# A change to a kernel

A Trainium2 kernel in raw Bass. Each change is traced through the code before it is run; then its result is given, and at the end why.

## The inputs

From the reference program:

~~~python
kernel_name = 'mk_flamingo_gated_d1_seqx_r4_635fb9'
~~~

The reference program's inputs, by name, type and shape:

~~~text
x: float32 [32, 128, 512]
ctx_512: float32 [32, 128, 128]
g_xattn: float32 [1]
g_ffn: float32 [1]
L0_xattn_Wq: float32 [2048, 512]
L0_xattn_w_kc_q: float32 [16, 128, 384]
L0_xattn_w_kc_kv: float32 [16, 128, 128]
L0_xattn_W_qr: float32 [16, 384, 64]
L0_xattn_W_kr: float32 [16, 128, 64]
L0_xattn_Wo: float32 [512, 2048]
L0_ffn_router: float32 [512, 8]
L0_ffn_w_up_gate: float32 [8, 512, 704]
L0_ffn_w_down: float32 [8, 352, 512]
L0_ffn_shared_w_up_gate: float32 [512, 2816]
L0_ffn_shared_w_down: float32 [1408, 512]
~~~

## The kernel

This version passes the check below. Parts that the changes do not touch are left out, as marked.

~~~python
from contextlib import ExitStack
import concourse.bass as bass
from concourse import mybir
F32 = mybir.dt.float32
BF16 = mybir.dt.bfloat16
I32 = mybir.dt.int32
F16 = mybir.dt.float16
ALU = mybir.AluOpType
ACT = mybir.ActivationFunctionType
AX = mybir.AxisListType
P = 128
NB = 32
S = 128
D = 512
KT = D // P
H = 16
R = 64
DQ = 384
NPAIR = H // 2
UPB = 4
NU = NB * UPB
NG = NB // 2
# ... lines 23 to 25 left out
E = 8
I = 352
CAP = 1280
J = 1408
JT = J // P
# ... lines 31 to 33 left out
IW = [P, P, I - 2 * P]
XW = KT * 2 * I + IT * D
XPIECE = XW // 4
TPX = CAP // P
NS = E * TPX
IP = IT * P
TOKEN_MID = NB * S // 2
HI, LO = 0, 1
PASSES = ((HI, HI), (HI, LO), (LO, HI))
# ... lines 43 to 49 stand in the diff
        def sem(name):
            return ctx.enter_context(nc.semaphore(name))
        def bank(name):
# ... lines 53 to 56 left out
        def words(n):
            at = taken[0]
            taken[0] += (n + 7) // 8 * 8
            assert taken[0] <= ARENA, taken[0]
# ... lines 61 to 67 stand in the diff
        gate_sb = words(2)
        tanh_sb = words(2)
        route_sb = words(2 * P + E + P)
# ... lines 71 to 73 left out
        logits = words(NB * E).rearrange("p (b e) -> p b e", e=E)
# ... lines 75 to 85 left out
        k_region = words(2 * NPAIR * 512)
# ... lines 87 to 111 left out
        pT = [halves(k_region[:, 5120 + i * 512:5632 + i * 512]).rearrange("p (l n) -> p l n", l=2) for i in range(4)]
# ... lines 113 to 115 left out
        x_ln = words(2 * D).rearrange("p (b n) -> p b n", b=2)
        xn1_rows = [halves(words(D)).rearrange("p (l n) -> p l n", l=2) for _ in range(2)]
        x1_region = words(2 * D)
        x1 = [r[:, i * D:(i + 1) * D] for r in (x1_region, k_region[:, 7168:8192]) for i in range(2)]
# ... lines 120 to 126 stand in the diff
        shifted = words(4)
        rstd = words(4)
        newton = words(4)
        work_region = arena[:, work_at:taken[0]]
        stage = words(2 * H * (D // 2 + 32))
# ... lines 132 to 150 left out
        def reuse(n, r=1):
            at = used[r]
# ... lines 153 to 161 left out
        either = reuse(8 * D)
# ... lines 163 to 184 left out
        o_bank = [bank("o0"), bank("o1")]
        p_bank = bank("p_bank")
        m_bank = bank("m_bank")
# ... lines 188 to 199 left out
        const_in, table_in = sem("const_in"), sem("table_in")
# ... lines 201 to 213 left out
        xn2_out = [sem("xn2_out0"), sem("xn2_out1")]
        scored, maxed, exped, inverted, normed = (sem("scored"), sem("maxed"), sem("exped"), sem("inverted"),
                                                  sem("normed"))
        share_hi, share_lo, pT_in = sem("share_hi"), sem("share_lo"), [sem(f"pT_in{i}") for i in range(4)]
        ct_mm, ct_hi, ct_lo = sem("ct_mm"), sem("ct_hi"), sem("ct_lo")
        o_mm, x1_done = sem("o_mm"), sem("x1_done")
        pr_mm, pr_hi, pr_lo = sem("pr_mm"), sem("pr_hi"), sem("pr_lo")
        xn2_rest, xn2_mid, xn2_lo = sem("xn2_rest"), sem("xn2_mid"), sem("xn2_lo")
        xT2_in, router_split = sem("xT2_in"), sem("router_split")
        xn1_hi, xn1_lo = sem("xn1_hi"), sem("xn1_lo")
        xT1_in = [sem("xT1_in0"), sem("xT1_in1")]
        lg_mm, lg_up, xn2_hi = sem("lg_mm"), sem("lg_up"), sem("xn2_hi")
        stat1, stat2 = sem("stat1"), sem("stat2")
        rsqrt_step, xn1_ready, xn2_ready = sem("rsqrt_step"), sem("xn1_ready"), sem("xn2_ready")
# ... lines 228 to 243 left out
        turn_begun, pad_zero = sem("turn_begun"), sem("pad_zero")
# ... lines 245 to 250 left out
        def wait(eng, s, c, per, it):
            if it is None:
                if c > 0:
                    eng.wait_ge(s, c)
            else:
                assert c > 0
                eng.wait_ge(s, it * per + c)
        def at(c, per, it):
            return c if it is None else it * per + c
        def run_steps(eng, step, last=LAST_STEP):
            for k in range(-12, LOOP_STEP):
                step(k, None)
            with eng.Fori(0, LOOPS) as it:
                for k in range(LOOP_STEP, LOOP_STEP + BODY):
                    step(k, it)
            for k in range(LOOP_STEP + BODY * LOOPS, last + 1):
                step(k, None)
        def within(i, n):
            return 0 <= i < n
# ... lines 270 to 279 left out
        def run_experts(eng, step, first=0, last=NS + 3):
# ... lines 281 to 295 left out
        def _(sp):
            def step(k, it):
                m = k % 8
                u = k + 3
                if within(u, NU):
                    wait(sp, share_lo, u + 1, 16, it)
                    if it is not None:
                        sp.sem_inc(turn_begun, 1)
                    sp.dma_start_transpose(pT[u % 4].rearrange("p l (h n) -> p (l h) n", h=4),
                                           share[u % 2].rearrange("p l n -> p (l n)")).then_inc(pT_in[u % 4], 16)
                if m == 1:
                    g = (k + 23) // 8
                    if within(g, NG):
                        wait(sp, ropeT_step, 5 * g, 10, it)
                        sp.dma_start(kvT_raw, kv_t[at(g, 2, it)]).then_inc(kvt_in, 16)
                if m == 5:
                    g = (k + 11) // 8
                    if within(g, NG):
                        wait(sp, ropeN_step, 6 * g, 12, it)
                        sp.dma_start(kvN_raw, kv_n[at(g, 2, it)]).then_inc(kvn_in, 16)
                if k % 4 == 0 and within(k // 4 - 1, NB):
                    b = k // 4 - 1
                    wait(sp, x1_done, b + 1, 4, it)
                    sp.dma_start(x1_d[at(b, 4, it)], x1[b % 4]).then_inc(x1_out[b % 2], 16)
                if m == 3:
                    g = k // 8 + 2
                    if within(g, NG):
                        for s in range(2):
                            wait(sp, xn1_lo, 2 * g + s + 1, 4, it)
                            if it is not None:
                                sp.sem_inc(turn_begun, 1)
# ... lines 327 to 329 left out
                if m == 4:
                    g = k // 8 + 3
# ... lines 332 to 361 stand in the diff
            def load_xs(g, it, parts=range(4)):
                for i in parts:
                    sp.dma_start_transpose(xs[g % 2].rearrange("p l t n -> p (l t) n")[:, :, i * S:(i + 1) * S],
                                           xn2_g[at(g, 2, it), i * S:(i + 1) * S]).then_inc(xs_in[g % 2], 16)
            wo_h = Wo_t.rearrange("(h k) n -> h k n", h=H)
            def load_m(h):
                wait(sp, mf_lo, h - 3, 0, None)
                sp.dma_start(mf_ring[:, h % 4, 0:D], wo_h[h]).then_inc(wo_in[h % 4], 16)
                sp.dma_start(mf_ring[:, h % 4, D:], w_kv[h]).then_inc(wo_in[h % 4], 16)
            def load_wsh(n):
                sp.wait_ge(m_mm, H)
                wait(sp, wsh_lo, n - 2, 0, None)
                sp.dma_start(wsh_raw[:, n % 3, :], w_shared[n // 2, :, (n % 2) * PIECE:(n % 2 + 1) * PIECE])\
                    .then_inc(wsh_in[n % 3], 16)
            def load_wx(n, it):
                wait(sp, wx_lo, n - 1, 8, it)
                sp.dma_start(wx_raw[:, n % 2, :], w_x[at(n // 4, 2, it), n % 4]).then_inc(wx_in[n % 2], 16)
            w_x = w_expert.rearrange("e p (r n) -> e r p n", r=4)
            w_qk4 = w_qk.rearrange("(t p) (c n) -> c p t n", t=3, c=4)
            W_qr4 = W_qr.rearrange("(t p) (c n) -> c p t n", t=3, c=4)
# ... lines 382 to 385 left out
            load_a(0)
# ... lines 387 to 393 stand in the diff
            Wq_h = Wq.rearrange("(h k) d -> k h d", h=H)
# ... lines 395 to 397 left out
            sp.dma_start(kr_stage, W_kr).then_inc(kr_in, 16)
            sp.dma_start(route_sb, route_const).then_inc(const_in, 16)
            sp.dma_start(token_sb, token_ids).then_inc(const_in, 16)
            sp.dma_start(gate_sb, gates).then_inc(const_in, 16)
            sp.dma_start(router_sb, router.rearrange("(t p) e -> p t e", t=KT)).then_inc(const_in, 16)
            for h in range(4):
                load_m(h)
            for k in range(-21, -12):
                step(k, None)
            for h in range(4, 8):
                load_m(h)
            run_steps(sp, step, NU - 2)
            sp.wait_ge(scored, NU // 2)
            for p in range(2):
                sp.wait_ge(xn2_out[p], 16 * 2)
# ... lines 413 to 424 stand in the diff
            for t in range(4):
# ... lines 426 to 431 left out
            xrow_v = xrow_d.rearrange("(e c p) d -> e c p d", e=E, p=P)
            def expert_step(k, it):
# ... lines 434 to 437 left out
                if within(i, NS):
                    wait(sp, xg_in[i % 4], 16 * (i // 4 + 1), 80, it)
                    if it is not None:
                        sp.sem_inc(turn_begun, 1)
# ... lines 442 to 444 left out
                if within(i, NS):
                    wait(sp, xo_up, i + 1, 20, it)
                    sp.dma_start(xrow_v[at(i // TPX, 2, it), i % TPX], xo[:, i % 4, :]).then_inc(xo_out[i % 4], 16)
                i = k - 1
                if within(i, NS):
                    wait(sp, xhl, i + 1, 20, it)
                    if it is not None:
                        sp.sem_inc(turn_begun, 1)
# ... lines 453 to 499 left out
        def _(pe):
            def step(k, it):
                m = k % 8
                u = k
                if within(u, NU):
# ... lines 505 to 511 left out
                    for h in range(4):
                        for a, w in PASSES:
                            mm = pe.matmul(o_bank[b % 2][:, :], lhsT=cT[u % 2][:, a, h, :], rhs=M_w[:, w, head_of(hg, h), :],
# ... lines 515 to 519 left out
                if within(u, NU):
# ... lines 521 to 525 left out
                    for n, (a, w) in enumerate(PASSES):
                        mm = pe.matmul(ctx_bank[u % 2][:, :], lhsT=kvN[g % 2][:, a, b % 2, :], rhs=pT[u % 4][:, w, :],
# ... lines 528 to 530 left out
                if within(u, NU) and u % 2 == 0:
# ... lines 532 to 535 left out
                    for i in range(4):
                        mp = 2 * hg + i
                        for n, (a, w) in enumerate(PASSES):
                            for s in range(2):
                                rows = slice(s * R, (s + 1) * R)
                                mm = pe.matmul(score_bank[s][:, i * S:(i + 1) * S], lhsT=qT[g % 2][rows, a, mp, cols],
                                               rhs=kT[g % 2][rows, w, mp, cols], start=(n == 0), stop=(n == 2))
                    mm.then_inc(scored, 1)
                q = k + 12
                if within(q, 8 * NG):
# ... lines 546 to 555 left out
                    for half in range(2):
# ... lines 557 to 559 left out
                        if j % 2 == 0:
                            for n in range(3 * KT):
                                t, (a, w) = n // 3, PASSES[n % 3]
                                mm = pe.matmul(o, lhsT=B_w[:, a, t, cols], rhs=xT1[g % 2][:, w, t, :],
                                               start=(n == 0), stop=(n == 3 * KT - 1))
                        else:
                            for n, (a, w) in enumerate(PASSES):
                                mm = pe.matmul(o, lhsT=Kr_w[:, a, cols], rhs=kvT[g % 2][:, w, :],
                                               start=(n == 0), stop=(n == 2))
                    mm.then_inc(pr_mm, 1)
                if -12 <= k < -4:
                    fuse_m(2 * (k + 12))
# ... lines 572 to 591 stand in the diff
                    pe.wait_ge(b_lo, 5 + h)
                else:
                    pe.wait_ge(m_lo, h - 1)
                for n, (a, w) in enumerate(PASSES):
                    mm = pe.matmul(o_bank[h % 2][:, :], lhsT=mf_w[:, h % 4, a, D:], rhs=mf_w[:, h % 4, w, 0:D],
                                   start=(n == 0), stop=(n == 2))
                mm.then_inc(m_mm, 1)
            for half in range(2):
                for h in range(8):
                    if h % 4 == 0:
                        pe.wait_ge(wa_in[2 * half + h // 4], 32)
                    for t in range(3):
# ... lines 604 to 610 stand in the diff
                half, t = n // KT, n % KT
                if n in (0, 3):
# ... lines 613 to 618 left out
                for h in range(8):
                    for i, (a, w) in enumerate(PASSES):
                        mm = pe.matmul(ab_bank[(n + 2) % 4][:, h * R:(h + 1) * R],
                                       lhsT=Wq_w[half][:, a, h, t * P:(t + 1) * P], rhs=A_w[:, w, 8 * half + h, :],
                                       start=(i == 0), stop=(i == 2))
                mm.then_inc(b_mm, 1)
            pe.wait_ge(const_in, 64)
            def gate_up(v, it, parts=(0, 1)):
                g, m = v // JT, v % JT
                wait(pe, h_mul, v - 1, 22, it)
                if m == 0:
                    wait(pe, xs_in[g % 2], 64 * (g // 2 + 1), 64, it)
                if g == 0:
                    pe.wait_ge(wsh_lo, 2 * (m + 1))
                for c in parts:
                    dst = (gate_bank, up_bank)[c][v % 2]
                    for n in range(3 * KT):
                        t, (a, w) = n // 3, PASSES[n % 3]
                        col = t * 2 * P + c * P
                        mm = pe.matmul(dst[:, :], lhsT=wsh[m][:, a, col:col + P], rhs=xs[g % 2][:, w, t, :],
                                       start=(n == 0), stop=(n == 3 * KT - 1))
                if 1 in parts:
                    mm.then_inc(gu_mm, 1)
            def down(v, it):
                g, m = v // JT, v % JT
                wait(pe, h_lo, v + 1, 22, it)
                for t in range(4):
                    if m == 0 and v > 0:
                        wait(pe, y_done, 4 * g - 3 + t, 8, it)
                    for n, (a, w) in enumerate(PASSES):
                        mm = pe.matmul(acc_bank[t][:, :], lhsT=hsh[v % 2][:, a, t * P:(t + 1) * P],
                                       rhs=wsh[m][:, w, KT * 2 * P:], start=(m == 0 and n == 0),
                                       stop=(m == JT - 1 and n == 2))
                    if v == 8 * JT - 1:
                        mm.then_inc(acc_mm, 1)
                if m == JT - 1 and v < 8 * JT - 1:
                    mm.then_inc(acc_mm, 1)
# ... lines 656 to 671 stand in the diff
                    pe.wait_ge(h_mul, 3)
                    pe.matmul(gate_bank[0][:, 0:N8], lhsT=route_sb[:, 0:P], rhs=mask32, start=True, stop=True)
# ... lines 674 to 677 left out
                if v == 14:
                    pe.wait_ge(h_mul, 13)
                    pe.wait_ge(onehots, 8)
                    for n in range(2 * NB):
                        mm = pe.matmul(gate_bank[0][:, 0:NS], lhsT=low_is[:, n // NB, n % NB, :],
                                       rhs=high_is[:, n // NB, n % NB, :], start=(n == 0), stop=(n == 2 * NB - 1))
# ... lines 684 to 692 stand in the diff
            down(21, None)
            pe.wait_ge(h_mul, 22)
# ... lines 695 to 700 left out
            def expert_gate_up(i, it):
# ... lines 702 to 706 left out
                for c, (banks, done) in enumerate(((gate_bank, xgate_mm), (up_bank, xup_mm))):
                    for n in range(3 * KT):
                        t, (a, w) = n // 3, PASSES[n % 3]
                        col = t * 2 * I + c * I
                        mm = pe.matmul(banks[i % 2][:, 0:I], lhsT=xgT[i % 4][:, a, t, :],
                                       rhs=wx[e % 2][:, w, col:col + I], start=(n == 0), stop=(n == 3 * KT - 1))
                    mm.then_inc(done, 1)
            def expert_down(i, it):
# ... lines 715 to 717 left out
                for j in range(IT):
                    for n, (a, w) in enumerate(PASSES):
                        col = KT * 2 * I + j * D
                        mm = pe.matmul(xd_bank[i % 2][:, :], lhsT=hxT[i % 4][0:IW[j], a, j, :],
                                       rhs=wx[e % 2][0:IW[j], w, col:col + D], start=(j == 0 and n == 0),
                                       stop=(j == IT - 1 and n == 2))
                mm.then_inc(xd_mm, 1)
# ... lines 725 to 738 left out
        def _(act):
            def step(k, it):
                m = k % 8
                u = k + 4
                if within(u, NU):
                    wait(act, normed, u + 1, 16, it)
                    wait(act, pT_in[(u - 2) % 4], 16 * ((u - 2) // 4 + 1), 64, it)
# ... lines 746 to 751 stand in the diff
                    for s in range(2):
                        wait(act, xn1_ready, 2 * g + s + 1, 4, it)
                        act.copy(xn1_rows[s][:, HI, :], x_ln[:, s, :]).then_inc(xn1_hi, 1)
                if k % 2 == 1:
                    exps(k + 6, it)
                u = k + 2
                if within(u, NU):
                    wait(act, ct_mm, u + 1, 16, it)
                    act.copy(cT[u % 2][:, HI].rearrange("p h n -> p (h n)"), ctx_bank[u % 2][:, :]).then_inc(ct_hi, 1)
                if k % 2 == 0:
                    exps(k + 6, it)
                upper_piece(k + 12, it)
                if -12 <= k < -4:
                    for h in (2 * (k + 12), 2 * (k + 12) + 1):
                        act.wait_ge(m_mm, h + 1)
                        act.copy(M_w[:, HI, h, :], o_bank[h % 2][:, :]).then_inc(m_hi, 1)
# ... lines 768 to 785 stand in the diff
                if within(u, NU):
                    wait(act, maxed, u + 1, 16, it)
                    for h in range(4):
                        mm = act.activation(prob[:, u % 4, h, :], score_bank[u % 2][:, h * S:(h + 1) * S], ACT.Exp,
                                            bias=neg_max[:, u % 4, h:h + 1], accum_out=den[:, u % 4, h:h + 1])
                    mm.then_inc(exped, 1)
            def upper_mf(h):
                act.wait_ge(wo_in[h % 4], 32 * (h // 4 + 1))
                wait(act, m_mm, h - 3, 0, None)
                act.copy(mf_w[:, h % 4, HI, :], mf_ring[:, h % 4, :]).then_inc(mf_hi, 1)
# ... lines 796 to 809 left out
            def split_wx(n, it):
# ... lines 811 to 814 left out
                act.copy(wx[e % 2][:, HI, r * XPIECE:(r + 1) * XPIECE], wx_raw[:, n % 2, :]).then_inc(wx_hi, 1)
# ... lines 816 to 819 left out
            def upper_wq(h):
                if h % 4 == 0:
                    act.wait_ge(wq_in[h // 4], 16)
                act.copy(Wq_w[h // 8][:, HI, h % 8, :], Wq_sb[:, h, :]).then_inc(wq_hi, 1)
# ... lines 824 to 840 left out
            act.copy(Kr_w[:, HI, :], kr_stage).then_inc(kr_hi, 1)
            act.wait_ge(const_in, 64)
            act.activation(tanh_sb, gate_sb, ACT.Tanh).then_inc(tanh_done, 1)
            for n in range(4, 8):
                upper_b(n)
# ... lines 846 to 855 stand in the diff
                if v == 4:
                    act.wait_ge(ranked, 1)
                    act.copy(rt_rank, gate_bank[0][:, 0:N8])
                    act.copy(rt_count, gate_bank[0][:, N8:2 * N8]).then_inc(rank_up, 1)
# ... lines 860 to 871 left out
            def expert_step(k, it):
# ... lines 873 to 879 left out
                if within(i, NS):
                    wait(act, xd_mm, i + 1, 20, it)
                    wait(act, xo_out[i % 4], 16 * (i // 4), 80, it)
                    act.copy(xo[:, i % 4, :], xd_bank[i % 2][:, :]).then_inc(xo_up, 1)
# ... lines 884 to 892 left out
        def _(dve):
            def lower(dst, src, hi):
                return dve.tensor_tensor(dst, src, hi, ALU.subtract)
            def step(k, it):
                m = k % 8
                c = k // 8
                g2, g1 = c - 1, c + 2
# ... lines 900 to 916 left out
                if within(u, NU):
                    wait(dve, share_hi, u + 1, 16, it)
                    lower(share[u % 2][:, LO, :], prob[:, u % 4].rearrange("p h n -> p (h n)"),
                          share[u % 2][:, HI, :]).then_inc(share_lo, 1)
                if k % 4 == 3 and within(k // 4, NB):
# ... lines 922 to 926 left out
                    dve.scalar_tensor_tensor(out=x1[b % 4], in0=o_bank[b % 2][:, :], scalar=tanh_sb[:, 0:1],
                                             in1=x1[b % 4], op0=ALU.mult, op1=ALU.add).then_inc(x1_done, 1)
                u = k + 2
                if within(u, NU):
                    wait(dve, ct_hi, u + 1, 16, it)
                    lower(cT[u % 2][:, LO].rearrange("p h n -> p (h n)"), ctx_bank[u % 2][:, :],
                          cT[u % 2][:, HI].rearrange("p h n -> p (h n)")).then_inc(ct_lo, 1)
# ... lines 934 to 936 left out
                if m == 2 and within(c + 2, NG):
# ... lines 938 to 943 stand in the diff
                    g, j = q // 8, q % 8
                    jp = slice(2 * (j // 2), 2 * (j // 2) + 2)
                    dst = (qT, kT)[j % 2][g % 2]
                    lower(dst[:, LO, jp, :], piece_bank(q)[:, :].rearrange("p (m n) -> p m n", m=2),
                          dst[:, HI, jp, :]).then_inc(pr_lo, 1)
# ... lines 949 to 969 stand in the diff
                    dve.bn_stats(stats[:, b % 2, :], x1[b % 4]).then_inc(stat2, 1)
                if m == 6 and within(c + 3, NG):
                    g = c + 3
# ... lines 973 to 978 stand in the diff
                    dve.tensor_reduce(neg_max[:, u % 4, :], score_bank[u % 2][:, :].rearrange("p (h n) -> p h n", h=4),
                                      AX.X, ALU.max, negate=True).then_inc(maxed, 1)
            def rsqrt_link(i, g2, g1, it):
                has2, has1 = within(g2, NG), within(g1, NG)
# ... lines 983 to 989 left out
                wait(dve, rsqrt_step, RSQRT_OPS * g1 + i - 1, 2 * RSQRT_OPS, it)
# ... lines 991 to 1019 left out
            def norm_2(s, g2, g1, it):
                if within(g2, NG):
                    b = 2 * g2 + s
                    wait(dve, rsqrt_step, RSQRT_OPS * (g1 + 1), 2 * RSQRT_OPS, it)
                    wait(dve, xn2_lo, b - 1, 4, it)
                    dve.tensor_scalar(xn2[:, s, :], x1[b % 4], mean_var[:, s, 0:1], rstd[:, s:s + 1],
                                      ALU.subtract, ALU.mult).then_inc(xn2_ready, 1)
# ... lines 1027 to 1034 left out
            def lower_b(n):
                dve.wait_ge(b_hi, n + 1)
                cols = slice((n // KT) * 512, (n // KT + 1) * 512)
                lower(B_w[:, LO, n % KT, cols], ab_bank[(n + 2) % 4][:, :], B_w[:, HI, n % KT, cols]).then_inc(b_lo, 1)
# ... lines 1039 to 1050 left out
            lower(Kr_w[:, LO, :], kr_stage, Kr_w[:, HI, :]).then_inc(kr_lo, 1)
# ... lines 1052 to 1054 left out
            for i in range(3):
                ins = dve.tensor_copy(router_w[:, :, i, :], router_sb)
                ins.then_inc(router_split, 1)
                if i < 2:
                    dve.wait_ge(router_split, 2 * i + 1)
# ... lines 1060 to 1066 stand in the diff
                wait(dve, h_mul, v + 1, 22, it)
                dve.tensor_copy(hsh[v % 2][:, HI, :], h32[v % 2]).then_inc(h_hi, 1)
                wait(dve, h_hi, v + 1, 22, it)
                lower(hsh[v % 2][:, LO, :], h32[v % 2], hsh[v % 2][:, HI, :]).then_inc(h_lo, 1)
            def add_shared(g, it):
                if g < 7:
                    wait(dve, acc_mm, g + 1, 2, it)
                wait(dve, y_in, 16 * (g + 1 if it is None and g < 2 else g + 3), 32, it)
                for t in range(4):
# ... lines 1076 to 1078 left out
                    dve.scalar_tensor_tensor(out=y_sb[:, t, :], in0=acc_bank[t][:, :], scalar=tanh_sb[:, 1:2],
                                             in1=y_sb[:, t, :], op0=ALU.mult, op1=ALU.add).then_inc(y_done, 1)
            def add_experts(t, it):
# ... lines 1082 to 1087 left out
                for c, done in enumerate((comb_1, comb_2)):
                    dve.scalar_tensor_tensor(out=y_sb[:, i, :], in0=r_sb[:, 2 * i + c, :],
                                             scalar=weight_now[:, 2 * i + c:2 * i + c + 1], in1=y_sb[:, i, :],
                                             op0=ALU.mult, op1=ALU.add).then_inc(done, 1)
# ... lines 1092 to 1155 left out
            def high_hot(r):
                c, rows = r // 2, slice(r % 2 * 16, r % 2 * 16 + 16)
                link(dve.tensor_tensor(high_is[:, c, rows, :],
                                       ramp_up[:, 0:NS].unsqueeze(1).broadcast_to([P, 16, NS]),
                                       slot_high[:, c, rows].unsqueeze(2).broadcast_to([P, 16, NS]), ALU.is_equal))
                dve.tensor_tensor(high_is[:, c, rows, :], high_is[:, c, rows, :],
                                  token_sb[:, rows].unsqueeze(2).broadcast_to([P, 16, NS]),
# ... lines 1163 to 1174 stand in the diff
                lower(wsh[n // 2][:, LO, cols], wsh_raw[:, n % 3, :], wsh[n // 2][:, HI, cols]).then_inc(wsh_lo, 1)
            attention_over(dve)
# ... lines 1177 to 1179 left out
            for v in range(2, 22):
# ... lines 1181 to 1196 left out
                if v == 13:
                    dve.wait_ge(slots_mm, 1)
                    dve.tensor_scalar(slot_tokens, gate_bank[0][:, 0:NS], float(TOKEN_MID), None,
                                      ALU.add).then_inc(slots_up, 1)
# ... lines 1201 to 1230 left out
        def _(pool):
# ... lines 1232 to 1234 left out
            def step(k, it):
# ... lines 1236 to 1241 left out
                if within(u, NU):
                    wait(pool, inverted, u + 1, 16, it)
# ... lines 1244 to 1257 stand in the diff
                                           ALU.subtract).then_inc(xn2_rest, 1)
                if m == 0 and within(c + 2, NG):
# ... lines 1260 to 1269 left out
                    link(pool.tensor_tensor(a, raw[:, 0], both(0), ALU.mult), 1)
                    link(pool.tensor_tensor(b, raw[:, 1], both(1), ALU.mult), 2)
# ... lines 1272 to 1279 stand in the diff
                        ins.then_inc(ropeN_step, 1)
                        wait(pool, ropeN_step, base + i, 12, it)
                    wait(pool, kvn_in, 16 * (g + 1), 32, it)
                    wait(pool, ct_mm, 8 * (g - 1), 16, it)
# ... lines 1284 to 1294 left out
            def lower_mf(h):
                pool.wait_ge(mf_hi, h + 1)
                pool.tensor_tensor(mf_w[:, h % 4, LO, :], mf_ring[:, h % 4, :], mf_w[:, h % 4, HI, :],
                                   ALU.subtract).then_inc(mf_lo, 1)
            def lower_wsh(n):
                pool.wait_ge(wsh_hi, n + 1)
                cols = slice((n % 2) * PIECE, (n % 2 + 1) * PIECE)
                pool.tensor_tensor(wsh[n // 2][:, LO, cols], wsh_raw[:, n % 3, :], wsh[n // 2][:, HI, cols],
# ... lines 1303 to 1309 stand in the diff
                pool.wait_ge(wq_hi, h + 1)
                pool.tensor_tensor(Wq_w[h // 8][:, LO, h % 8, :], Wq_sb[:, h, :], Wq_w[h // 8][:, HI, h % 8, :],
# ... lines 1312 to 1315 left out
            run_steps(pool, step)
            def wait_first(s, c, per, it, i):
                wait(pool, s, c, per, it)
                if it is not None:
                    pool.tensor_tensor(waited[:, i:i + 1], one, one, ALU.add)
# ... lines 1321 to 1328 left out
            def gather(i, it):
                e = i // TPX
                wait_first(xgT_in[i % 4], 16 * (i // 4), 80, it, i % (2 * TPX))
                if i % TPX == 0:
                    cols = at(TPX * e, 2 * TPX, it)
                    pool.tensor_copy(ids[:, e % 2, :], slot_tokens[:, cols:cols + TPX] if it is None else
                                     slot_tokens[:, bass.ds(cols, TPX)]).then_inc(ids_now, 1)
# ... lines 1336 to 1374 left out
def kernel(**inputs):
# ... lines 1376 to 1381 left out
    kv_t = ctxt.transpose(0, 3, 1, 2)
    kv_t = np.stack([kv_t, np.concatenate([kv_t[:, P // 2:], kv_t[:, :P // 2]], axis=1)], axis=2)
# ... lines 1384 to 1389 left out
    w_shared = np.concatenate([gu, f["L0_ffn_shared_w_down"].reshape(JT, P, D)], axis=2)
# ... lines 1391 to 1393 left out
    w_expert = np.concatenate([gu, dn], axis=2)
    arrays = {
        "x": f["x"],
        "kv_t": np.ascontiguousarray(kv_t.reshape(NG, P, 2, 2 * S)),
        "kv_n": np.ascontiguousarray(ctxt.transpose(0, 2, 1, 3)),
        "gates": np.ascontiguousarray(np.broadcast_to(np.concatenate([f["g_xattn"], f["g_ffn"]]), (P, 2))),
        "Wq": f["L0_xattn_Wq"],
        "w_qk": np.ascontiguousarray(f["L0_xattn_w_kc_q"].transpose(2, 0, 1).reshape(DQ, H * P)),
        "W_qr": np.ascontiguousarray(f["L0_xattn_W_qr"].transpose(1, 0, 2).reshape(DQ, H * R)),
        "W_kr": np.ascontiguousarray(f["L0_xattn_W_kr"].transpose(1, 0, 2).reshape(P, H * R)),
        "w_kv": f["L0_xattn_w_kc_kv"],
# ... lines 1405 to 1411 stand in the diff
                                       np.broadcast_to(E - np.arange(E), (P, E)),
                                       np.broadcast_to(np.arange(P), (P, P))], axis=1).astype(np.float32),
        "token_ids": (np.arange(NB)[None, :] * P + np.arange(P)[:, None] - TOKEN_MID).astype(np.float32),
    }
    args = [nc.dram_tensor(k, a.shape, mybir.dt.from_np(a.dtype), kind="ExternalInput").ap()
            for k, a in arrays.items()]
    out = nc.dram_tensor("result", (NB, S, D), F32, kind="ExternalOutput").ap()
# ... lines 1419 to 1421 left out
~~~

## The check

Each version is built for the chip and then run in the instruction-level simulator with its race detector on. The run must end, and the outputs must be finite and agree with the reference within bounds. A version can fail by a data race, a semaphore race, a deadlock, NaN or inf, wrong values, a read of memory that it has not written, or a refusal by the build. The simulator fills memory that was never written with NaN and refuses most reads of bytes that still belong to an earlier tile.

## Change 1, to the kernel above

~~~diff
--- before.py
+++ after.py
@@ -43,7 +43,7 @@
 FIRST_STEP, LOOP_STEP, LOOPS, LAST_STEP = -24, 16, 5, 135
 FFN_FIRST = 98
 BODY = 16
-def build(nc, x, kv_t, kv_n, gates, Wq, w_qk, W_qr, W_kr, w_kv, Wo_t, router, tables, ident, w_shared, w_expert,
+def build(nc, x, kv_t, kv_n, gates, Wq, w_qk, W_qr, W_kr, w_kv, Wo_t, router, tables, w_shared, w_expert,
           route_const, token_ids, out):
     ctx = ExitStack()
     with ctx:
@@ -61,7 +61,6 @@
             return arena[:, at:at + n]
         def halves(region):
             return region.bitcast(BF16)
-        ident_sb = words(P)
         table_sb = words(4 * P)
         router_sb = words(KT * E).rearrange("p (t e) -> p t e", t=KT)
         router_w = halves(words(KT * 3 * E // 2)).rearrange("p (t w e) -> p t w e", t=KT, w=3)
@@ -120,7 +119,10 @@
         factor_at = taken[0]
         xn2 = words(2 * D).rearrange("p (b n) -> p b n", b=2)
         xn2_rows = [halves(words(3 * D // 2)).rearrange("p (l n) -> p l n", l=3) for _ in range(2)]
-        xT2 = halves(words(768)).rearrange("p (l t n) -> p l t n", l=3, t=KT)
+        xT2_region = words(3 * D // 2)
+        def xT2(b):
+            region = xT2_region if b < NB - 1 else k_region[:, 5120:5888]
+            return halves(region).rearrange("p (l t n) -> p l t n", l=3, t=KT)
         stats = words(4 * 6).rearrange("p (c n) -> p c n", c=4)
         mean_var = words(8).rearrange("p (c n) -> p c n", c=4)
         var_eps = words(4)
@@ -332,30 +334,36 @@
                     if within(g, NG) and g > 0:
                         wait(sp, xn1_lo, 2 * g, 4, it)
                         sp.dma_start(x_ln, x_g[at(g, 2, it)]).then_inc(xln_in, 16)
-                if m == 4:
+                if m == 5:
                     g = k // 8 - 1
                     for b in (2 * g + 4, 2 * g + 5):
                         if within(b, NB):
                             wait(sp, x1_out[b % 2], 16 * (b // 2 - 1), 32, it)
                             wait(sp, xn2_ready, b - 3, 4, it)
                             sp.dma_start(x1[b % 4], x[at(b, 4, it)]).then_inc(xres_in[b % 2], 16)
-                if m in (4, 6):
-                    b = 2 * (k // 8 - 1) + (m - 4) // 2
+                if m in (6, 7):
+                    b = 2 * (k // 8 - 1) + m - 6
                     if within(b, NB):
                         wait(sp, xn2_lo, b + 1, 4, it)
                         sp.dma_start(xn2_b[at(b, 4, it)],
                                      xn2_rows[b % 2][:, 0:2, :].rearrange("p l n -> p (l n)"))\
                             .then_inc(xn2_out[b % 2], 16)
-                        wait(sp, lg_mm, b, 4, it)
-                        if it is not None:
-                            sp.sem_inc(turn_begun, 1)
-                        sp.dma_start_transpose(xT2.rearrange("p l t n -> p (l t) n"),
-                                               xn2_rows[b % 2].rearrange("p l n -> p (l n)")).then_inc(xT2_in, 16)
+                if m == 6:
+                    turn_xn2(2 * (k // 8 - 1), it)
+                if m == 0 and k // 8 - 2 < NG - 1:
+                    turn_xn2(2 * (k // 8 - 2) + 1, it)
                 if -12 <= k < -8:
                     load_m(2 * (k + 12) + 8)
                     load_m(2 * (k + 12) + 9)
                 if it is None and (k - FFN_FIRST) % 2 == 1 and within((k - FFN_FIRST + 1) // 2, 12):
                     load_wsh((k - FFN_FIRST + 1) // 2)
+            def turn_xn2(b, it):
+                if within(b, NB):
+                    wait(sp, lg_mm, b if b < NB - 1 else 0, 4, it)
+                    if it is not None:
+                        sp.sem_inc(turn_begun, 1)
+                    sp.dma_start_transpose(xT2(b).rearrange("p l t n -> p (l t) n"),
+                                           xn2_rows[b % 2].rearrange("p l n -> p (l n)")).then_inc(xT2_in, 16)
             x_g = x.rearrange("(g b) s d -> g s b d", b=2)
             xn2_b = xn2_d.rearrange("(b s) n -> b s n", b=NB)
             xn2_g = xn2_d.rearrange("(g r) n -> g r n", g=8)
@@ -387,7 +395,6 @@
             sp.dma_start(x_ln, x_g[0]).then_inc(xln_in, 16)
             load_a(1)
             step(-23, None)
-            sp.dma_start(ident_sb, ident).then_inc(table_in, 16)
             sp.dma_start(table_sb, tables).then_inc(table_in, 16)
             load_a(2)
             load_a(3)
@@ -413,12 +420,16 @@
             load_xs(0, None)
             for k in range(NU - 1, LAST_STEP + 1):
                 step(k, None)
+            sp.wait_ge(ct_mm, NU)
+            turn_xn2(NB - 1, None)
+            load_wsh(12)
+            load_wsh(13)
             x1_t = x1_d.rearrange("(g b) s d -> g s b d", b=4)
             y_t = y_d.rearrange("(g b) s d -> g s b d", b=4)
             attention_over(sp)
             load_xs(1, None)
             sp.dma_start(y_sb, x1_t[0]).then_inc(y_in, 16)
-            for n in range(12, 2 * JT):
+            for n in range(14, 2 * JT):
                 load_wsh(n)
             sp.wait_ge(gu_mm, 11)
             load_xs(2, None)
@@ -572,20 +583,21 @@
                     fuse_m(2 * (k + 12) + 1)
                 misc(k, it)
             def misc(k, it):
-                m = k % 8
                 c = k // 8
-                if m in (5, 7):
-                    b = 2 * (c - 1) + (m - 5) // 2
-                    if within(b, NB):
-                        wait(pe, xT2_in, 16 * (b + 1), 64, it)
+                if k % 8 in (7, 1):
+                    b = 2 * (c - 1) if k % 8 == 7 else 2 * c - 3
+                    if within(b, NB - 2):
                         wait(pe, lg_up, b, 4, it)
-                        if b == 0:
-                            pe.wait_ge(router_split, 5)
-                        for n in range(3 * KT):
-                            mm = pe.matmul(m_bank[:, 0:3 * E], lhsT=xT2[:, n // KT, n % KT, :],
-                                           rhs=router_w[:, n % KT].rearrange("p w e -> p (w e)"),
-                                           start=(n == 0), stop=(n == 3 * KT - 1))
-                        mm.then_inc(lg_mm, 1)
+                        route(b, m_bank, it)
+            def route(b, bank, it):
+                wait(pe, xT2_in, 16 * (b + 1), 64, it)
+                if b == 0:
+                    pe.wait_ge(router_split, 5)
+                for n in range(3 * KT):
+                    mm = pe.matmul(bank[:, 0:3 * E], lhsT=xT2(b)[:, n // KT, n % KT, :],
+                                   rhs=router_w[:, n % KT].rearrange("p w e -> p (w e)"),
+                                   start=(n == 0), stop=(n == 3 * KT - 1))
+                mm.then_inc(lg_mm, 1)
             def fuse_m(h):
                 pe.wait_ge(mf_lo, h + 1)
                 if h < 2:
@@ -604,7 +616,7 @@
                         mm = pe.matmul(ab_bank[half][:, h * R:(h + 1) * R], lhsT=wqk_sb[:, t, 8 * half + h, :],
                                        rhs=wqr_sb[:, t, 8 * half + h, :], start=(t == 0), stop=(t == 2))
                 mm.then_inc(a_mm, 1)
-            pe.wait_ge(table_in, 32)
+            pe.wait_ge(table_in, 16)
             for k in range(FIRST_STEP, -12):
                 step(k, None)
             for n in range(8):
@@ -656,16 +668,16 @@
             for k in range(-12, NU):
                 step(k, None)
             gate_up(0, None)
-            for k in range(NU, LAST_STEP - 2):
+            for k in range(NU, LAST_STEP + 1):
                 step(k, None)
-            gate_up(1, None, (0,))
-            step(LAST_STEP - 2, None)
+            pe.wait_ge(lg_up, NB - 2)
+            gate_up(1, None)
+            gate_up(2, None, (0,))
             pe.wait_ge(x1_done, NB)
+            for b in (NB - 2, NB - 1):
+                route(b, o_bank[b % 2], None)
+            pe.wait_ge(lg_up, NB)
             down(0, None)
-            for k in range(LAST_STEP - 1, LAST_STEP + 1):
-                step(k, None)
-            pe.wait_ge(x1_done, NB)
-            pe.wait_ge(lg_up, NB)
             for v in range(22):
                 if v == 4:
                     pe.wait_ge(masked, 1)
@@ -684,9 +696,9 @@
                     mm.then_inc(slots_mm, 1)
                     down(13, None)
                     pe.wait_ge(slots_up, 1)
-                if v == 1:
-                    gate_up(1, None, (1,))
-                if v > 1:
+                if v == 2:
+                    gate_up(2, None, (1,))
+                if v > 2:
                     gate_up(v, None)
                 if v not in (0, 1, 4, 14):
                     down(v - 1, None)
@@ -746,6 +758,18 @@
                     act.copy(share[u % 2][:, HI, :], prob[:, u % 4].rearrange("p h n -> p (h n)"))\
                         .then_inc(share_hi, 1)
                 c = k // 8
+                if m in (5, 6):
+                    b = 2 * (c - 1) + m - 5
+                    if within(b, NB):
+                        wait(act, xn2_rest, b + 1, 4, it)
+                        act.copy(xn2_rows[b % 2][:, 1, :], xn2[:, b % 2, :]).then_inc(xn2_mid, 1)
+                if m in (4, 5):
+                    b = 2 * (c - 1) + m - 4
+                    if within(b, NB):
+                        wait(act, xn2_ready, b + 1, 4, it)
+                        wait(act, xn2_out[b % 2], 16 * (b // 2), 32, it)
+                        wait(act, xT2_in, 16 * (b - 1), 64, it)
+                        act.copy(xn2_rows[b % 2][:, HI, :], xn2[:, b % 2, :]).then_inc(xn2_hi, 1)
                 if m == 2 and within(c + 2, NG):
                     g = c + 2
                     wait(act, xT1_in[(g - 1) % 2], 32 * ((g - 1) // 2 + 1), 32, it)
@@ -768,18 +792,6 @@
                     for h in (2 * (k + 12) + 4, 2 * (k + 12) + 5):
                         if h < H:
                             upper_mf(h)
-                if m in (3, 4):
-                    b = 2 * (c - 1) + m - 3
-                    if within(b, NB):
-                        wait(act, xn2_rest, b + 1, 4, it)
-                        act.copy(xn2_rows[b % 2][:, 1, :], xn2[:, b % 2, :]).then_inc(xn2_mid, 1)
-                if m in (2, 3):
-                    b = 2 * (c - 1) + m - 2
-                    if within(b, NB):
-                        wait(act, xn2_ready, b + 1, 4, it)
-                        wait(act, xn2_out[b % 2], 16 * (b // 2), 32, it)
-                        wait(act, xT2_in, 16 * (b - 1), 64, it)
-                        act.copy(xn2_rows[b % 2][:, HI, :], xn2[:, b % 2, :]).then_inc(xn2_hi, 1)
                 if it is None and (k - FFN_FIRST) % 2 == 0 and within((k - FFN_FIRST) // 2, 12):
                     split_wsh((k - FFN_FIRST) // 2)
             def exps(u, it):
@@ -846,10 +858,8 @@
             def silu_step(v, it):
                 wait(act, gu_mm, v + 1, 22, it)
                 act.activation(silu[v % 2], gate_bank[v % 2][:, :], ACT.Silu).then_inc(silu_done, 1)
-            run_steps(act, step, NU + 3)
+            run_steps(act, step)
             silu_step(0, None)
-            for k in range(NU + 4, LAST_STEP + 1):
-                step(k, None)
             silu_step(1, None)
             attention_over(act)
             for v in range(1, 22):
@@ -938,6 +948,8 @@
                     for s in range(2):
                         wait(dve, xn1_hi, 2 * (c + 2) + s + 1, 4, it)
                         lower(xn1_rows[s][:, LO, :], x_ln[:, s, :], xn1_rows[s][:, HI, :]).then_inc(xn1_lo, 1)
+                if m == 4:
+                    norm_2(1, g2, g1, it)
                 q = k + 12
                 if within(q, 8 * NG):
                     wait(dve, pr_hi, q + 1, 16, it)
@@ -949,21 +961,16 @@
                 links(*((4, 5) if m == 0 else (7, 8, 9, 10, 11)))
                 if m == 1:
                     norm_1(g1, it)
+                if m == 3:
                     norm_2(0, g2, g1, it)
-                if m == 2:
-                    norm_2(1, g2, g1, it)
                 if -12 <= k < -4:
                     for h in (2 * (k + 12), 2 * (k + 12) + 1):
                         dve.wait_ge(m_hi, h + 1)
                         lower(M_w[:, LO, h, :], o_bank[h % 2][:, :], M_w[:, HI, h, :]).then_inc(m_lo, 1)
-                if m in (6, 0):
-                    b = 2 * (c - 1) if m == 6 else 2 * c - 3
-                    if within(b, NB):
-                        wait(dve, lg_mm, b + 1, 4, it)
-                        parts = m_bank[:, 0:3 * E].rearrange("p (w e) -> p e w", w=3)
-                        dve.tensor_reduce(logits[:, b, :] if it is None else logits[:, bass.ds(at(b, 4, it), 1), :],
-                                          parts if it is None else parts.unsqueeze(1), AX.X, ALU.add)\
-                            .then_inc(lg_up, 1)
+                if m in (0, 2):
+                    b = 2 * c - 4 if m == 0 else 2 * c - 3
+                    if within(b, NB - 2):
+                        logits_of(b, m_bank, it)
                 if k % 4 == 3 and within(k // 4, NB):
                     b = k // 4
                     wait(dve, x1_done, b + 1, 4, it)
@@ -973,6 +980,11 @@
                     wait(dve, xln_in, 16 * (g + 1), 32, it)
                     for s in range(2):
                         dve.bn_stats(stats[:, 2 + s, :], x_ln[:, s, :]).then_inc(stat1, 1)
+            def logits_of(b, bank, it):
+                wait(dve, lg_mm, b + 1, 4, it)
+                parts = bank[:, 0:3 * E].rearrange("p (w e) -> p e w", w=3)
+                dve.tensor_reduce(logits[:, b, :] if it is None else logits[:, bass.ds(at(b, 4, it), 1), :],
+                                  parts if it is None else parts.unsqueeze(1), AX.X, ALU.add).then_inc(lg_up, 1)
             def row_max(u, it):
                 if within(u, NU):
                     wait(dve, scored, u // 2 + 1, 8, it)
@@ -1060,7 +1072,7 @@
                     dve.tensor_tensor(router_sb, router_sb, router_w[:, :, i, :], ALU.subtract)\
                         .then_inc(router_split, 1)
                     dve.wait_ge(router_split, 2 * i + 2)
-            run_steps(dve, step, LAST_STEP - 2)
+            run_steps(dve, step)
             def hidden(v, it):
                 wait(dve, silu_done, v + 1, 22, it)
                 dve.tensor_tensor(h32[v % 2], silu[v % 2], up_bank[v % 2][:, :], ALU.mult).then_inc(h_mul, 1)
@@ -1163,12 +1175,9 @@
                                   ALU.mult).then_inc(onehots, 1)
             ramp_up = route_sb[:, 2 * P + E:]
             hidden(0, None)
-            for k in range(LAST_STEP - 1, LAST_STEP + 1):
-                step(k, None)
-            dve.wait_ge(lg_mm, NB)
-            dve.tensor_reduce(logits[:, NB - 1, :], m_bank[:, 0:3 * E].rearrange("p (w e) -> p e w", w=3), AX.X,
-                              ALU.add).then_inc(lg_up, 1)
             hidden(1, None)
+            for b in (NB - 2, NB - 1):
+                logits_of(b, o_bank[b % 2], None)
             def lower_wsh(n):
                 dve.wait_ge(wsh_hi, n + 1)
                 cols = slice((n % 2) * PIECE, (n % 2 + 1) * PIECE)
@@ -1244,14 +1253,14 @@
                     pool.tensor_tensor(prob[:, u % 4], prob[:, u % 4],
                                        rden[:, u % 4, :].unsqueeze(2).broadcast_to([P, 4, S]),
                                        ALU.mult).then_inc(normed, 1)
-                if m in (3, 4):
-                    b = 2 * (c - 1) + m - 3
+                if m in (5, 6):
+                    b = 2 * (c - 1) + m - 5
                     if within(b, NB):
                         wait(pool, xn2_mid, b + 1, 4, it)
                         pool.tensor_tensor(xn2_rows[b % 2][:, 2, :], xn2[:, b % 2, :], xn2_rows[b % 2][:, 1, :],
                                            ALU.subtract).then_inc(xn2_lo, 1)
-                if m in (2, 3):
-                    b = 2 * (c - 1) + m - 2
+                if m in (4, 5):
+                    b = 2 * (c - 1) + m - 4
                     if within(b, NB):
                         wait(pool, xn2_hi, b + 1, 4, it)
                         pool.tensor_tensor(xn2[:, b % 2, :], xn2[:, b % 2, :], xn2_rows[b % 2][:, HI, :],
@@ -1272,8 +1281,8 @@
                     link(pool.tensor_tensor(kvT[g % 2][:, HI, :], rope_a, rope_b, ALU.add), 3)
                     link(pool.tensor_tensor(a, a, b, ALU.add), 4)
                     link(pool.tensor_tensor(kvT[g % 2][:, LO, :], rope_a, kvT[g % 2][:, HI, :], ALU.subtract), 5)
-                if m == 4 and within((k + 4) // 8, NG):
-                    g = (k + 4) // 8
+                if m == 1 and within((k + 7) // 8, NG):
+                    g = (k + 7) // 8
                     a, b = (r.rearrange("p (b n) -> p b n", b=2) for r in (rope_a, rope_b))
                     base = 6 * g
                     def link(ins, i):
@@ -1303,7 +1312,7 @@
                                    ALU.subtract).then_inc(wsh_lo, 1)
             pool.memset(one, 1.0).then_inc(zeroed, 1)
             pool.wait_ge(zeroed, 1)
-            pool.wait_ge(table_in, 32)
+            pool.wait_ge(table_in, 16)
             for k in range(FIRST_STEP, -12):
                 step(k, None)
             for h in range(1, H, 2):
@@ -1405,7 +1414,6 @@
         "Wo_t": np.ascontiguousarray(f["L0_xattn_Wo"].T),
         "router": f["L0_ffn_router"],
         "tables": np.concatenate([cos.T, sin.T, cos, sin], axis=1).astype(np.float32),
-        "ident": np.eye(P, dtype=np.float32),
         "w_shared": w_shared,
         "w_expert": w_expert,
         "route_const": np.concatenate([np.triu(np.ones((P, P)), 1), np.ones((P, P)),
~~~

### Trace

1. Hunks in order.
- `ident`, `ident_sb` and its load are removed; the `table_in` waits go 32→16 on PE and Pool.
- `xT2(b)`: the old region for b<31, `k_region[:, 5120:5888]` for b=31.
- SP: `x1` reload at m=5, `xn2` store at m=6,7, transposes through `turn_xn2` at m=6 and m=0 (`lg_mm`, `xT2_in`).
- SP tail: `ct_mm` wait, `turn_xn2(31)`, `load_wsh(12)` and `(13)` ahead of `attention_over`.
- PE: `route` at m=7,1 for b<30 in `m_bank`; b=30,31 in `o_bank`; `gate_up(1)`, `gate_up(2,(0,))`, `down(0)` reordered.
- ACT: `xn2_hi` at m=4,5, `xn2_mid` at m=5,6; the silus follow all steps.
- DVE: `norm_2` at m=3,4; `logits_of` at m=0,2 and in the tail.
- Pool: `xn2_rest` at m=4,5, `xn2_lo` at m=5,6; ropeN at m=1.

2. `table_in`. One DMA remains, `table_sb`, worth 16, and both printed waits are 16. The `build` signature and `arrays` lose the same entry, so the positions still match.

3. The xn2 chain, with c=k//8, even b=2c-2.
- DVE m=3 gives `xn2_ready` b+1; ACT m=4 HI; Pool m=4 rest; ACT m=5 mid; Pool m=5 lo; SP m=6 waits `xn2_lo` b+1, stores, transposes.
- The odd batch runs one step later; its store at m=7 carries the `xn2_lo` wait, which precedes its transpose at the next m=0.
- Can `norm_2` overwrite `xn2[:, s]` early? `wait(dve, xn2_lo, b - 1` covers batch b-2.
- Can ACT overwrite `xn2_rows[b % 2]` early? `xT2_in` 16(b-1) is transpose b-2, `xn2_out` 16(b//2) is store b-2. For b=3 (k=21), transpose 1 was issued at k=16, so the wait can be met.
- Loop constants stay positive: k=16 gives b=1 on SP (`lg_mm` 1) and b=0 on DVE (`lg_mm` 1); k=20 gives b=2 on ACT (16, 16). Each body has four batches, matching strides 4, 32, 64.

4. `xT2_region` and `m_bank`, b<30. Transpose b waits `lg_mm` b, which is route b-1 finished. Route of even b runs at m=7, odd b=2c-3 at m=1; logits at m=0 and m=2. Sequence: turn 0 k=14, route k=15, logits k=16; turn 1 k=16, route k=17, logits k=18; turn 2 k=22. `wait(pe, lg_up, b` keeps the next route off the bank until the DVE has read it. Last: turn 29 k=128 (14<15), route k=129, logits k=130; turn 30 k=134 waits `lg_mm` 30, met by route 29. Every wait points at an earlier step, so no cycle forms.

5. `x1` reload at m=5: b=2c+2 and 2c+3 wait `xn2_ready` 2c-1 and 2c, given at m=3 and m=4. First use is at k=4b+3=8c+11. The `x1_out` counts are not altered by the diff.

6. `xT2_in` in the tail. For b≤30 only one transpose is ever in flight, since turn b waits for route b-1, which waited `xT2_in` 16b. For b=31 the line is `wait(sp, lg_mm, b if b < NB - 1 else 0, 4, it)`, and `wait` skips c=0. What orders turn 31 behind the completion of turn 30?
- SP after turn 30 (k=134): step 135 waits `xn2_lo` 32, then `sp.wait_ge(ct_mm, NU)`.
- `xn2_lo` 32 goes back through Pool k=134 to ACT's HI for b=31, which waits `xT2_in` 16·30=480, that is turn 29 only.
- `ct_mm` 128 was reached before PE's tail and carries nothing about turn 30.
- The only wait for 496 is `wait(pe, xT2_in, 16 * (b + 1)` in `route(30, o_bank[0])`, which comes after `gate_up(1)`, `gate_up(2,(0,))` and `x1_done`; SP does not wait for it before turn 31.

So turns 30 and 31 can both be in flight on `xT2_in`, from 480 to 512, with a wait at 496 between. The Trainium skill, "DMA: Bandwidth & Descriptors", states that completion is not FIFO per issuing engine, and that with two DMAs on one semaphore the later one's early engine completions can fill the count. The wait for 496 can be met by a mix of increments while `xT2_region` is partly stale. This is a semaphore race at route 30. The wait for 512 in route 31 is sound.

7. `xT2(31)` memory. Words 5120–5888 are `pT[0]` and half of `pT[1]`; 768 words hold 3·4·128 bf16. Their last readers are the context matmuls, closed by `ct_mm` NU. The transpose writes all of it before route 31 reads. What reuses `k_region` after `attention_over`, and what that function waits on, is left out.

8. PE tail.
- `gate_up(1)` follows `lg_up` 30, given at DVE k=130.
- `gate_up(2,(0,))` writes `gate_bank[0]` after `h_mul` 1, which follows `silu_done` 1, so the Silu read is finished. ACT reaches `silu_step(0)` after step 135, and the waits of its last steps (480, `xn2_rest` 32) need nothing from PE's tail.
- Routes 30 and 31 write `o_bank` after `x1_done` 32 and start with `start=(n == 0)`.
- DVE runs `hidden(0)`, `hidden(1)` (needs `gu_mm` 2, given by `gate_up(1)`), then `logits_of` at `lg_mm` 31 and 32, on banks 0 and 1, so its read of bank 0 never meets route 31.
- `down(0)` follows `lg_up` 32. At v=2 the up half increments `gu_mm` to 3, then `down(1)`. The counts hold. The aliasing of gate, up and acc banks is left out.

9. `load_wsh(12)` waits `wsh_lo` 10, freeing slot 0 (piece 9); 13 waits 11, slot 1 (piece 10). Pieces up to 11 are split by k=120, so SP is not held against the tail.

10. ropeN at m=1: g=c+1 as before, three steps earlier. `kvN_raw` for g arrives at k=8g-11, use is at 8g-7, guarded by `kvn_in`. `ct_mm` 8(g-1) frees `kvN[g % 2]`. Loop values g=3,4 equal the old ones. It now follows ropeT (m=0) closely on `rope_a`, `rope_b`; ropeT's last operation goes through `link(..., 5)`, whose body is left out.

11. Weighing. The steady-state reordering closes on printed waits, and no deadlock, illegal operand or unwritten read was found. The one open fault is step 6: the dropped `lg_mm` wait lets two transposes share `xT2_in` with a wait at 496 between them, on every run of the tail. If the detector credits same-queue transposes in order, the run would pass; a data race on `xT2_region` is the other possible label. The forecast is a semaphore race at `route(30)`.

Verdict before the run: it fails with a semaphore race (chance of passing: 38 in 100).

### Result

The version failed with a semaphore race.

~~~text
SemaphoreRace: PE (I-8518) waits for semaphore $163 xT2_in >= 496, which can be met by SP (I-674) (incremented it to 496) and also by SP (I-678) (incremented it to 512): on hardware the wait may pass after either.
~~~

## Trying a fix

Step 6 found this fault. PE I-8518 is the `xT2_in` wait for 496 in `route(NB - 2, ...)`; SP I-674 and I-678 are turns 30 and 31. The repair must order turn 31's increments after turn 30's; an SP wait for 496 does so and keeps turn 31 early.

~~~diff
--- before.py
+++ after.py
@@ -422,4 +422,5 @@
                 step(k, None)
             sp.wait_ge(ct_mm, NU)
+            sp.wait_ge(xT2_in, 16 * (NB - 1))
             turn_xn2(NB - 1, None)
             load_wsh(12)
~~~

The count 16 * (NB - 1) is 496, exactly turns 0 to 30, and SP issues turn 31 only after it, so 496 can no longer mix the two. Turn 30 depends on route 29, not on SP's later work, so no cycle forms. No count or space changes. What remains is a second fault that the first one hid: likely the tail's bank aliases or the reuse of `k_region`, whose lines are left out. That keeps the odds below certainty. Chance of passing: 80 in 100.

The patched version passed the check.

The run passed and confirms the wait at 496; the patched version was not run on a chip. The patch cures the fault. It gives up the overlap of turns 30 and 31, and SP reaches `load_wsh(12)` and `load_wsh(13)` only after turn 30 completes. "The repair must order turn 31's increments after turn 30's" is too strong: ordering them after PE's wait, or a separate semaphore, would also do.

## Why change 1 failed

The deciding rule comes from the Trainium skill, "DMA: Bandwidth & Descriptors": completion is not FIFO per issuing engine, and a later DMA's early completions can fill a count that both share. Before the change, `wait(sp, lg_mm, b, 4, it)` stood for every batch, so the previous route, and with it the previous transpose, was finished before the next transpose was issued. A chip can be harmed, as route 30 may read a partly stale `xT2_region` (not run).

The trace in hindsight. Step 6 decided it, and it holds. The result settles the doubt in step 11: at this wait for 496 the detector does not take the increments of the two same-queue transposes as ordered, and it labels the fault a semaphore race. Steps 7, 8 and 10 rested in part on left-out lines (`attention_over`, bank aliasing, the body of ropeT's `link`); the patched version leaves those places unchanged and passes, so the check finds no fault there. The trace named no second fault, and none showed.

To carry over. When a change gives one DMA of a stream its own buffer and drops the wait that serialised it, check the completion semaphore too: if two DMAs can be in flight on one semaphore with a wait for less than the later one's total, the later one has to be issued after the earlier one's full count has arrived or after that wait has passed, or each needs its own semaphore.
